# A change to a kernel

A Trainium2 kernel in raw Bass. Each change is traced through the code before it is run; then its result is given, and at the end why.

## The inputs

The reference program's inputs, by name, type and shape:

~~~text
L0_attn_x: float32 [8, 512, 128]
L0_attn_alpha: float32 []
L0_attn_Wq: float32 [128, 128]
L0_attn_bq: float32 [128]
L0_attn_Wk: float32 [128, 128]
L0_attn_bk: float32 [128]
L0_attn_Wv: float32 [128, 128]
L0_attn_bv: float32 [128]
L0_attn_W_o: float32 [16, 8, 8]
L0_attn_Wfc: float32 [128, 128]
L0_attn_bfc: float32 [128]
L0_ffn_router_w: float32 [8, 128]
L0_ffn_expert_bias: float32 [8]
L0_ffn_w1: float32 [8, 256, 128]
L0_ffn_w3: float32 [8, 256, 128]
L0_ffn_w2: float32 [8, 128, 256]
L0_ffn_sw1: float32 [2, 256, 128]
L0_ffn_sw3: float32 [2, 256, 128]
L0_ffn_sw2: float32 [2, 128, 256]
L1_attn_Wq: float32 [128, 128]
L1_attn_Wk: float32 [128, 128]
L1_attn_Wv: float32 [128, 128]
L1_attn_Wo: float32 [128, 128]
L1_ffn_w_g: float32 [8, 128]
L1_ffn_c_fc: float32 [8, 128, 512]
L1_ffn_c_proj: float32 [8, 512, 128]
~~~

## The kernel

This version passes the check below. Parts that the changes do not touch are left out, as marked.

~~~python
from contextlib import ExitStack
import concourse.bass as bass
from concourse import mybir
ALU = mybir.AluOpType
ACT = mybir.ActivationFunctionType
AX = mybir.AxisListType
F32 = mybir.dt.float32
F32R = mybir.dt.float32r
BF16 = mybir.dt.bfloat16
I32 = mybir.dt.int32
P = 128
B, S, D = 8, 512, 128
TOK = B * S
TPC = S // P
TILES = TOK // P
H, HD = 16, 8
E = 8
# ... lines 18 to 28 left out
FAR = float(2 ** 21)
def macaron(nc, x, alpha, w_qkv0, bias_rows0, wo0, wo0_t, wfc0, router0, expert_bias, up0, down0,
            w_qkv1, wo1, router1, up1, down1, out, stop_after=99):
    ctx = ExitStack()
    with ctx:
# ... lines 34 to 37 left out
        ps = ctx.enter_context(nc.psum_tensor("ps", [P, 8, 512], F32))
        X = sb("X", [P, TILES, D])
        XT = sb("XT", [P, TOK])
        dn1 = sb("dn1", [P, U1, HB1, D])
        ident = sb("ident", [P, P])
        ident_b = sb("ident_b", [P, P], BF16)
        before = sb("before", [P, P], BF16)
# ... lines 45 to 47 left out
        rw = [sb("rw0", [P, E]), sb("rw1", [P, E])]
# ... lines 49 to 59 left out
        xT_c = sb("xT_c", [P, S])
# ... lines 61 to 101 left out
        def tiles_of(c):
            return X[:, bass.ds(TPC * c, TPC), :]
        def norm_stats_vector(eng, s, i, c):
            eng.drain()
            for t in range(TPC):
                eng.bn_stats(bn[:, t, :], X[:, bass.ds(TPC * c + t, 1), :].rearrange("p a d -> p (a d)"))
            eng.drain()
            for t in range(TPC):
                eng.bn_aggr(mv[:, t, :], bn[:, t, :])
            eng.drain()
            eng.tensor_scalar(var_eps[:, :], mv[:, :, 1], EPS, None, ALU.add).then_inc(s["var_ready"], 1)
        def norm_apply_vector(eng, s, i, c):
            eng.wait_ge(s["rstd_ready"], i + 1)
            eng.wait_ge(s["tr_done"], i + 1)
            for t in range(TPC):
                last = eng.tensor_scalar(xn[:, t, :], X[:, bass.ds(TPC * c + t, 1), :].rearrange("p a d -> p (a d)"),
                                         mv[:, t, 0:1], rstd[:, t:t + 1], ALU.subtract, ALU.mult)
            last.then_inc(s["xn_ready"], 1)
        def norm_logits_vector(eng, s, i, c, lay, bank=7):
            eng.wait_ge(s["lg_done"], i + 1)
            lg = ps[:, bank, 0:TPC * E].rearrange("p (t e) -> p t e", e=E)
            dst = logits[:, bass.ds(TPC * c, TPC), :]
            eng.tensor_tensor(dst, lg, ebias[:, lay, :].unsqueeze(1).to_broadcast([P, TPC, E]),
                              ALU.add).then_inc(s["lg_copied"], 1)
        def norm_gpsimd(eng, s, i):
            eng.wait_ge(s["var_ready"], i + 1)
            eng.tensor_tensor(rstd[:, :], var_eps[:, :], half_neg[:, :], ALU.pow).then_inc(s["rstd_ready"], 1)
        def norm_turn_tensor(eng, s, i, bank=6):
# ... lines 130 to 134 left out
        def norm_logits_tensor(eng, s, i, lay, bank=7):
# ... lines 136 to 141 left out
        def norm_scalar(eng, s, i, c, lay, bank=6):
# ... lines 143 to 148 left out
            eng.sem_inc(s["tr_done"], 1)
        def norm_credits_scalar(eng, s):
            eng.sem_inc(s["xt_copied"], 2)
# ... lines 152 to 185 left out
        def ffn_tensor(eng, s, lay, XS, hl, yT, w_hi, w_lo, dn_hi, dn_lo, nxt):
            U, HB, G = ffn_shape(lay)
# ... lines 188 to 191 left out
            def up(c, p, done, j):
# ... lines 193 to 198 left out
                for g in range(G):
                    bank = (j * G + g) % 4
# ... lines 201 to 249 left out
        def gated_scalar(eng, s, h, hl, yT, nxt):
            U, HB, G = ffn_shape(0)
# ... lines 252 to 286 left out
        def squared_scalar(eng, s, h, hl, yT, nxt):
            U, HB, G = ffn_shape(1)
# ... lines 289 to 311 left out
        def add_y_vector(eng, s, c, p):
            eng.wait_ge(s["y_back"], c + 1)
            x_c = tiles_of(c - 1)
            eng.tensor_tensor(x_c, x_c, ps[:, 4 + p, :].rearrange("p (t d) -> p t d", d=D), ALU.add).then_inc(s["x_added"], 1)
# ... lines 316 to 324 left out
        def gated_vector(eng, s, h, hl, nxt):
            U, HB, G = ffn_shape(0)
# ... lines 327 to 350 left out
        def squared_vector(eng, s, h, hl, cwb, loads, nxt):
            U, HB, G = ffn_shape(1)
# ... lines 353 to 386 left out
        def gated_gpsimd(eng, s, XS, h, cwb, loads, nxt):
            U, HB, G = ffn_shape(0)
# ... lines 389 to 405 left out
        def squared_gpsimd(eng, s, XS, h, hl, nxt):
            U, HB, G = ffn_shape(1)
# ... lines 408 to 557 left out
        def tail_steps(s, lay, rows_of, on, oT, rden, bank=OUT):
            def turn_out_tensor(eng, n, t):
                eng.wait_ge(s["ot_copied"], TPC * n)
                eng.wait_ge(s["on_ready"], TPC * n + t)
                for g in range(4):
                    last = eng.transpose(ps[:, bank, g * P:(g + 1) * P], rows_of(t, g), ident[:, :])
                last.then_inc(s["on_tr"], 1)
            def divide_vector(eng, n, t):
                eng.wait_ge(s["on_tr"], TPC * n + t + 1)
                v = ps[:, bank, :].rearrange("p (h r) -> p h r", r=32)
                eng.reciprocal(rden, v[:, :, HD])
                eng.drain()
                eng.tensor_tensor(on[:, t, :].rearrange("p (h d) -> p h d", d=HD), v[:, :, 0:HD],
                                  rden.unsqueeze(2).to_broadcast([P, H, HD]), ALU.mult).then_inc(s["on_ready"], 1)
# ... lines 572 to 585 left out
            def residual_vector(eng, n, chunk):
                eng.wait_ge(s["o_done"], n)
                x_c = tiles_of(chunk)
# ... lines 589 to 610 left out
                s = sems["P"]
# ... lines 612 to 715 left out
        def ffn_phase(name, lay, nxt):
# ... lines 717 to 720 left out
            U, HB, G = ffn_shape(lay)
# ... lines 722 to 801 left out
        def attn0():
# ... lines 803 to 805 left out
            TURNED = 3 * TPC
# ... lines 807 to 812 left out
            with ExitStack() as st:
                def ab(n, shape, dt=F32):
                    return sb(f"{name}_{n}", shape, dt, st)
                QA = ab("QA", [P, 2, TPC, H, 32], F32R)
                KA = ab("KA", [P, TPC, H, 32], F32R)
                VA = ab("VA", [P, TPC, H, 32])
                QT = ab("QT", [P, 2, S], F32R)
                KT = ab("KT", [P, 4, S], F32R)
                KZ = ab("KZ", [P, 2, 4, S], F32R)
                QZ = ab("QZ", [P, 2, 4, S], F32R)
                OT = ab("OT", [P, 4, S])
                rden = ab("rden", [P, H])
                on, oT = xn, xT_c
# ... lines 826 to 836 left out
                pad_ready = sem("A0_pad_ready")
# ... lines 838 to 845 left out
                def body(block):
                    @block.gpsimd
                    def _(eng):
# ... lines 849 to 860 left out
                        def rows_q(k, p):
                            q3 = qs[:, 0].rearrange("p t (h d) -> p (t h) d", d=HD)
# ... lines 863 to 869 left out
                        def rows_k(k):
                            k3 = qs[:, 1].rearrange("p t (h d) -> p (t h) d", d=HD)
# ... lines 872 to 895 left out
                        def chunk(c, p, done):
                            turned = 2 + TURNED * c
                            norm_gpsimd(eng, s, c)
                            spread(turned, 1)
                            x_c = tiles_of(c)
# ... lines 901 to 919 left out
                    def _(eng):
# ... lines 921 to 958 left out
                        def chunk(c, p, done):
                            first = done == 0
                            for n in range(UNITS):
# ... lines 962 to 973 left out
                                if n % 4 == 2:
                                    if first and g == 0:
                                        eng.wait_ge(s["qk_tr"], number + 1)
                                        eng.sem_inc(s["taken"], 1)
# ... lines 978 to 1008 left out
                    def _(eng):
                        norm_credits_vector(eng, s, nxt)
                        eng.sem_inc(s["on_ready"], TPC)
# ... lines 1012 to 1031 left out
                        eng.wait_ge(pad_ready, 1)
# ... lines 1033 to 1050 left out
                        def take_q(k):
                            eng.wait_ge(s["pj_done"], 3 * k + 1)
                            if not (isinstance(k, int) and k == 0):
                                eng.wait_ge(s["asm_done"], 2 * k - 1)
                            eng.scalar_tensor_tensor(out=qs[:, 0],
# ... lines 1056 to 1058 left out
                                                     op0=ALU.mult, op1=ALU.add).then_inc(s["qs_ready"], 1)
                        def take_k(k):
                            eng.wait_ge(s["pj_done"], 3 * k + 2)
                            if not (isinstance(k, int) and k == 0):
                                eng.wait_ge(s["asm_done"], 2 * k)
                            eng.tensor_tensor(qs[:, 1], ps[:, SPARE, :].rearrange("p (t d) -> p t d", d=D),
                                              bk[:, :].unsqueeze(1).to_broadcast([P, TPC, D]),
                                              ALU.add).then_inc(s["qs_ready"], 1)
                        take_q(0)
                        take_k(0)
                        def maxima(c, p, n):
                            g, t = n // 4, n % 4
                            _, _, w0, w1 = window(t)
                            for i in range(2):
                                h = 2 * n + i
                                eng.wait_ge(s["sc_done"], c * HALVES + h + 1)
                                eng.sem_inc(s["half_begun"], 1)
# ... lines 1076 to 1081 left out
                        def chunk(c, p, done):
                            first = done == 0
# ... lines 1084 to 1112 left out
                    def _(eng):
                        norm_credits_tensor(eng, s)
                        eng.sem_inc(s["on_tr"], TPC)
# ... lines 1116 to 1122 left out
                        def turn(number, src, g):
                            eng.wait_ge(s["taken"], number)
                            for t in range(TPC):
                                last = eng.transpose(
                                    ps[:, TURN, t * P:(t + 1) * P],
                                    src[:, t, 4 * g:4 * g + 4, :].rearrange("p h r -> p (h r)").bitcast(F32),
                                    ident[:, :])
                            last.then_inc(s["qk_tr"], 1)
# ... lines 1131 to 1157 left out
                        def outputs(c, u):
# ... lines 1159 to 1164 left out
                            if m == 0 and not (isinstance(n, int) and n == 0):
                                eng.wait_ge(s["ot_copied"], TPC * c + g)
# ... lines 1167 to 1176 left out
                        eng.wait_ge(s["asm_done"], 2)
                        turn(0, KA, 0)
                        turn(1, QA[:, 0], 0)
                        def chunk(c, p, done):
                            first = done == 0
                            for n in range(UNITS):
# ... lines 1183 to 1196 left out
                                if n % 4 == 0:
                                    if g == 3:
                                        eng.wait_ge(s["asm_done"], 2 * (c + 2))
# ... lines 1200 to 1202 left out
                                if n % 4 == 2:
# ... lines 1204 to 1209 left out
                                    else:
                                        eng.wait_ge(s["taken"], number)
                                        eng.sem_inc(s["qk_tr"], 1)
# ... lines 1213 to 1217 left out
                                if n == 1:
                                    eng.wait_ge(s["qs_ready"], 2 * (c + 1))
                                    if done == 2:
                                        eng.wait_ge(s["x_added"], c - 1)
# ... lines 1222 to 1244 left out
                        for n in range(LAST):
# ... lines 1246 to 1251 left out
                            if n == 3:
                                eng.wait_ge(s["x_added"], B - 1)
# ... lines 1254 to 1261 left out
                        eng.wait_ge(s["x_added"], B)
# ... lines 1263 to 1266 left out
        def attn1():
# ... lines 1268 to 1271 left out
            GR = H // 2
            UR, YR = 4, 6
            SETS = H // 4
            PAIRS = H // 2
            ROWS = 6
            STEPS = 2 * H
            TURNS = 2 * GR
            EARLY = TURNS // 2
            VC = 16
            with ExitStack() as st:
                def ab(n, shape, dt=F32):
                    return sb(f"{name}_{n}", shape, dt, st)
# ... lines 1284 to 1289 stand in the diff
                OT = ab("OT", [P, SETS, S])
                Um = ab("U", [P, UR, TPC, S])
                Y = ab("Y", [P, YR - 2, TPC, S])
                sq = ab("sq", [P, S])
                nrm = ab("nrm", [P, 4, 2, TPC * H])
                sides = ab("sides", [P, 2, 2, TPC * H])
# ... lines 1296 to 1310 left out
                QA = up1_hi[:, :, :].rearrange("p u n -> p (u n)").rearrange("p (h r) -> p h r", r=64)
                KA = up1_lo[:, :, :].rearrange("p u n -> p (u n)").rearrange("p (h r) -> p h r", r=64)
                on = xn
                pad_ready = sem("A1_pad_ready")
                def rows_of_bank(bank):
                    return ps[:, bank, :].rearrange("p (h d) -> p h d", d=HD)
# ... lines 1317 to 1328 left out
                def gate(eng):
                    eng.tensor_tensor(gated[:, :], half_neg[:, 0:1], half_neg[:, 0:1], ALU.mult)
                    eng.drain()
                def load_rows_gpsimd(eng, c):
                    eng.wait_ge(s["k_done"], c + 1)
                    gate(eng)
                    eng.tensor_copy(xa[:, :], XT[:, bass.ds(((c + 1) % B) * S, S)]).then_inc(s["xa_ready"], 1)
                def load_values_gpsimd(eng, c, first):
                    if not first:
                        eng.wait_ge(s["lg_done"], c)
                        gate(eng)
                    eng.tensor_copy(xT_c[:, :], XT[:, bass.ds(c * S, S)]).then_inc(s["xv_ready"], 1)
                def take_q_vector(eng, k, bank):
                    eng.wait_ge(s["q_done"], k + 1)
                    q3 = rows_of_bank(bank)
                    eng.tensor_copy(QA[:, :, 0:16].rearrange("p h (a d) -> p h a d", d=HD),
                                    q3.unsqueeze(2).to_broadcast([P, TPC * H, 2, HD]))
                    eng.tensor_copy(sq[:, :], ps[:, bank, :])
                    eng.drain()
                    eng.tensor_tensor(sq[:, :], ps[:, bank, :], sq[:, :], ALU.mult)
                    eng.tensor_tensor(QA[:, :, 16:24], q3, QA[:, :, 0:8].bitcast(F32),
                                      ALU.subtract).then_inc(s["q_taken"], 1)
                    eng.drain()
                    eng.tensor_reduce(nrm[:, 0, 0], sq[:, :].rearrange("p (h d) -> p h d", d=HD), AX.X, ALU.add)
                    eng.drain()
                def take_k_vector(eng, k, bank):
                    eng.wait_ge(s["k_done"], k + 1)
                    k3 = rows_of_bank(bank)
                    eng.tensor_scalar(KA[:, :, 0:32].rearrange("p h (a r) -> p h a r", a=2)[:, :, :, 0:HD],
                                      k3.unsqueeze(2).to_broadcast([P, TPC * H, 2, HD]), -2.0, None, ALU.mult)
                    eng.tensor_copy(sq[:, :], ps[:, bank, :])
                    eng.drain()
                    eng.tensor_tensor(sq[:, :], ps[:, bank, :], sq[:, :], ALU.mult)
                    eng.scalar_tensor_tensor(out=KA[:, :, 8:16], in0=k3, scalar=-2.0, in1=KA[:, :, 0:8].bitcast(F32),
                                             op0=ALU.mult, op1=ALU.subtract).then_inc(s["k_taken"], 1)
                    eng.drain()
                    eng.tensor_reduce(nrm[:, 0, 1], sq[:, :].rearrange("p (h d) -> p h d", d=HD), AX.X, ALU.add)
                    eng.drain().then_inc(s["sums_ready"], 1)
                def take_v_vector(eng, k, bank):
                    eng.wait_ge(s["v_done"], k + 1)
                    eng.wait_ge(s["pvh_done"], k * PAIRS + 1)
                    eng.tensor_copy(VA[:, 0:TPC * H * VC].rearrange("p (h r) -> p h r", r=VC)[:, :, 0:HD],
                                    rows_of_bank(bank)).then_inc(s["v_taken"], 1)
                def column(a, j):
                    return a[:, :, j:j + 1].rearrange("p h r -> p (h r)")
                def sides_gpsimd(eng, k):
                    eng.wait_ge(s["sums_ready"], k + 1)
                    gate(eng)
                    eng.tensor_copy(column(QA, 24), nrm[:, 0, 0])
                    eng.tensor_copy(column(KA, 26), nrm[:, 0, 1])
                    eng.tensor_scalar(nrm[:, 1], nrm[:, 0], -1.0, 1.0, ALU.mult, ALU.add)
                    eng.drain()
                    eng.tensor_scalar(nrm[:, 2], nrm[:, 1], 0.0, None, ALU.is_equal)
                    eng.tensor_tensor(column(QA, 25), nrm[:, 0, 0], column(QA, 24).bitcast(F32), ALU.subtract)
                    eng.tensor_tensor(column(KA, 27), nrm[:, 0, 1], column(KA, 26).bitcast(F32), ALU.subtract)
                    eng.drain()
                    eng.tensor_tensor(nrm[:, 3], nrm[:, 1], nrm[:, 2], ALU.add)
                    eng.tensor_copy(column(QA, 40), nrm[:, 2, 0])
                    eng.drain().then_inc(s["sides_ready"], 1)
                    eng.tensor_scalar(column(QA, 38), nrm[:, 1, 0], 0.0, None, ALU.is_gt)
                    eng.tensor_scalar(column(QA, 39), nrm[:, 1, 0], 0.0, None, ALU.is_lt)
                    eng.tensor_scalar(column(KA, 38), nrm[:, 1, 1], 0.0, FAR, ALU.is_le, ALU.mult)
                    eng.tensor_scalar(column(KA, 39), nrm[:, 1, 1], 0.0, FAR, ALU.is_ge, ALU.mult)
# ... lines 1392 to 1402 stand in the diff
                    def signs(a):
                        return sides[:, :, a, :].rearrange("p n h -> p h n")
                    for part in (0, 1):
                        eng.tensor_copy(place(QA)[:, :, :, part], signs(0))
                    for part in (0, 2):
                        eng.tensor_copy(place(KA)[:, :, :, part], signs(1))
# ... lines 1409 to 1415 stand in the diff
                        last = eng.transpose(
                            ps[:, bank, t * P:(t + 1) * P],
                            src[:, t * H + 2 * g:t * H + 2 * g + 2, :].rearrange("p h r -> p (h r)").bitcast(F32),
                            ident[:, :])
                    last.then_inc(s["qk_tr"], 1)
                def turned_vector(eng, k, i, bank=ROWS):
# ... lines 1422 to 1429 stand in the diff
                    eng.tensor_copy(oT[:, :], ps[:, ROWS, :]).then_inc(s["oT_ready"], 1)
                def turn_norm_tensor(eng, n):
                    eng.wait_ge(s["xn_ready"], n + 1)
                    eng.wait_ge(s["x_added"], n)
                    for t in range(TPC):
                        last = eng.transpose(ps[:, ROWS, t * P:(t + 1) * P], xn[:, t, :], ident[:, :])
                    last.then_inc(s["tr_done"], 1)
                def add_back_vector(eng, n, chunk):
                    eng.wait_ge(s["o_done"], n)
                    eng.tensor_tensor(xa[:, :].rearrange("p (t d) -> p t d", d=D), tiles_of(chunk),
                                      ps[:, ROWS, :].rearrange("p (t d) -> p t d", d=D), ALU.add).then_inc(s["x_added"], 1)
                    eng.drain()
                    for t in range(TPC):
                        eng.bn_stats(bn[:, t, :], xa[:, t * D:(t + 1) * D])
                    eng.drain()
                    for t in range(TPC):
                        eng.bn_aggr(mv[:, t, :], bn[:, t, :])
                    eng.drain()
                    eng.tensor_scalar(var_eps[:, :], mv[:, :, 1], EPS, None, ALU.add).then_inc(s["var_ready"], 1)
                def apply_norm_gpsimd(eng, n, chunk):
                    norm_gpsimd(eng, s, n)
                    eng.drain()
                    for t in range(TPC):
                        eng.tensor_scalar(xn[:, t, :], xa[:, t * D:(t + 1) * D], mv[:, t, 0:1], rstd[:, t:t + 1],
                                          ALU.subtract, ALU.mult)
                    eng.drain().then_inc(s["xn_ready"], 1)
                    eng.tensor_copy(tiles_of(chunk), xa[:, :].rearrange("p (t d) -> p t d", d=D))
                    eng.drain()
                def copy_norm_vector(eng, n):
                    eng.wait_ge(s["tr_done"], n + 2)
                    eng.tensor_copy(xT_c[:, :], ps[:, ROWS, :]).then_inc(s["xt_copied"], 1)
                def keep_norm_gpsimd(eng, n, chunk):
                    eng.wait_ge(s["xt_copied"], n)
                    gate(eng)
                    eng.tensor_copy(XT[:, bass.ds(chunk * S, S)], xT_c[:, :])
                def score_tensor(eng, n):
                    eng.wait_ge(s["xt_copied"], n)
                    for t in range(TPC):
                        last = eng.matmul(ps[:, ROWS, t * E:(t + 1) * E], xT_c[:, t * P:(t + 1) * P],
                                          rw[nxt][:, :], start=True, stop=True)
                    last.then_inc(s["lg_done"], 1)
                def out_copy_vector(eng, c, g):
                    eng.wait_ge(s["pvh_done"], c * PAIRS + 2 * g + 3)
                    eng.tensor_copy(OT[:, g, :], ps[:, OUT, :]).then_inc(s["ot_copied"], 1)
                def body(block):
                    @block.gpsimd
                    def _(eng):
                        eng.tensor_copy(xa[:, :], XT[:, 0:S]).then_inc(s["xa_ready"], 1)
                        eng.memset(QA[:, :, 26:28].bitcast(F32), 1.0)
                        eng.memset(KA[:, :, 24:26].bitcast(F32), 1.0)
                        eng.memset(KA[:, :, 40:41].bitcast(F32), FAR)
                        eng.memset(VA[:, :], 0.0)
                        eng.drain()
                        eng.memset(VA[:, 0:TPC * H * VC].rearrange("p (h r) -> p h r", r=VC)[:, :, HD:HD + 1], 1.0)
                        eng.drain().then_inc(pad_ready, 1)
# ... lines 1485 to 1491 stand in the diff
                            load_rows_gpsimd(eng, c)
                            load_values_gpsimd(eng, c, first)
                            for h in range(0, 4):
                                add(c, m, h)
                            sides_gpsimd(eng, c + 1)
                            for h in range(4, 8):
                                add(c, m, h)
                            assemble_gpsimd(eng, c + 1)
                            if not first:
                                apply_norm_gpsimd(eng, c, last_chunk(c))
                            for h in range(8, H):
                                add(c, m, h)
# ... lines 1504 to 1522 stand in the diff
                                    y = y_two(m, h) if joined else flat(y_slot(m, h))
                                    u = u_two(h) if joined else flat(Um[:, h % UR])
                                    if not first or h >= YR:
                                        eng.wait_ge(s["pvh_done"], c * PAIRS + h // 2 - 1)
                                    eng.wait_ge(s["u_ready"], c * STEPS + TPC * (h // 2 + 1))
                                    eng.activation(y, u, ACT.Sqrt, bias=1.0)
                                    eng.activation(u, u, ACT.Sqrt).then_inc(s["s_ready"], 2 if joined else 1)
                                eng.preload_act_table_set("natural_log_exp_and_others")
                                for h in (h0, h0 + 2):
                                    y = y_two(m, h)
                                    eng.wait_ge(s["t_ready"], c * H + h + 2 + UR)
                                    eng.activation(y, y, ACT.Ln)
                                    eng.drain()
                                    eng.activation(y, y, ACT.Exp, scale=-2.0).then_inc(s["y_exp"], 2)
                        main(0, 0, True)
                        main(1, 1, False)
# ... lines 1539 to 1544 stand in the diff
                        norm_credits_vector(eng, s, nxt)
                        eng.sem_inc(s["lg_copied"], 1)
                        eng.sem_inc(s["var_ready"], 1)
                        eng.sem_inc(s["xn_ready"], 1)
                        eng.sem_inc(s["on_ready"], TPC)
                        def main(c, m, first):
                            tail = not first
                            before_c = last_chunk(c)
                            def relu(n):
                                pair, kt = n // TPC, n % TPC
                                if kt == 0:
                                    eng.wait_ge(s["t_ready"], c * H + 2 * pair + 2)
                                eng.wait_ge(s["d_done"], c * STEPS + n + 1)
                                eng.tensor_scalar(u_step(n), d_pair(n), 0.0, None, ALU.max).then_inc(s["dp_vector"], 1)
                            def scale(n):
                                eng.wait_ge(s["g_done"], c * STEPS + n + 1)
                                eng.wait_ge(s["dp_vector"], c * STEPS + n + 1)
                                u = u_step(n)
                                eng.scalar_tensor_tensor(out=u, in0=g_pair(), scalar=CLAMP, in1=u, op0=ALU.min,
                                                         op1=ALU.mult).then_inc(s["u_ready"], 1)
                            def burst(g, after):
                                n0 = 8 * g
                                relu(n0)
                                for i in range(8):
                                    if i < 7:
# ... lines 1570 to 1579 stand in the diff
                            burst(0, after0)
                            take_q_vector(eng, c + 1, 6)
                            take_k_vector(eng, c + 1, 4)
                            take_v_vector(eng, c, 5)
                            if tail:
# ... lines 1585 to 1598 left out
                            for i in range(4):
                                turned_vector(eng, c + 1, i, WINDOW_BANKS[i])
                            def after3(i):
                                if i < 4:
                                    turned_vector(eng, c + 1, 4 + i)
                                if i == 3:
                                    out_copy_vector(eng, c, 1)
                                if tail and i == 4:
                                    copy_norm_vector(eng, c)
# ... lines 1608 to 1618 stand in the diff
                            for i in range(TURN):
                                main(TURN * k + (i + 2), (i + 2) % TURN, False)
# ... lines 1621 to 1631 stand in the diff
                        norm_credits_tensor(eng, s)
                        eng.sem_inc(s["tr_done"], 1)
                        eng.sem_inc(s["lg_done"], 1)
                        eng.sem_inc(s["on_tr"], TPC)
                        eng.sem_inc(s["pvh_done"], 1)
                        def outputs(c, m, pair, kts):
                            if kts[0] == 0:
                                eng.wait_ge(s["y_exp"], c * H + 2 * pair + 2)
                                if pair == 0:
                                    eng.wait_ge(s["v_taken"], c + 1)
                                if pair % 2 == 0:
                                    eng.wait_ge(s["ot_copied"], c * SETS + pair // 2)
# ... lines 1644 to 1651 left out
                        def main(c, m, first):
                            before_m = (m + TURN - 1) % TURN
                            def difference(n):
                                pair, kt = n // TPC, n % TPC
                                if kt == 0:
                                    eng.wait_ge(s["turned"], c * TURNS + 2 * pair + 2)
                                if not (first and n < 2):
                                    eng.wait_ge(s["dp_vector"], c * STEPS + n - 1)
# ... lines 1660 to 1664 left out
                            def factor(n):
                                pair, kt = n // TPC, n % TPC
                                if not (first and n == 0):
                                    eng.wait_ge(s["u_ready"], c * STEPS + n)
# ... lines 1669 to 1683 left out
                            def turn(k, i):
                                eng.wait_ge(s["turned"], k * TURNS + i)
                                turn_tensor(eng, k, i)
                            def turn_four(k, i0):
                                for i in range(3):
                                    turn_tensor(eng, k, i0 + i, WINDOW_BANKS[i])
                                eng.wait_ge(s["turned"], k * TURNS + i0 + 1)
                                turn_tensor(eng, k, i0 + 3, WINDOW_BANKS[3])
                            def pair_in_burst(n, m, pair, i):
                                if i in (4, 5):
                                    outputs(n, m, pair, (i - 4,))
# ... lines 1695 to 1712 stand in the diff
                            eng.wait_ge(s["turned"], (c + 1) * TURNS)
                            eng.wait_ge(s["xa_ready"], c + 2)
                            project_rows_tensor(eng, xa, 0, 6, "q_done")
                            eng.wait_ge(s["u_ready"], c * STEPS + 8)
                            project_rows_tensor(eng, xa, 1, 4, "k_done")
                            eng.wait_ge(s["xv_ready"], c + 1)
                            project_rows_tensor(eng, xT_c, 2, 5, "v_done")
                            if not first:
                                outputs(c - 1, before_m, 7, (0, 1, 2, 3))
                            eng.wait_ge(s["q_taken"], c + 2)
                            eng.wait_ge(s["k_taken"], c + 2)
# ... lines 1724 to 1739 left out
                            eng.wait_ge(s["asm_done"], c + 2)
                            if not first:
                                eng.wait_ge(s["x_added"], c)
                            eng.wait_ge(s["u_ready"], c * STEPS + 24)
                            turn_four(c + 1, 0)
                            outputs(c, m, 3, (0, 1, 2, 3))
                            eng.wait_ge(s["turned"], (c + 1) * TURNS + 4)
                            def after3(i):
                                if i < 4:
                                    turn(c + 1, 4 + i)
                                if not first and i == 4:
                                    eng.wait_ge(s["turned"], (c + 1) * TURNS + EARLY)
                                    turn_norm_tensor(eng, c)
                                if not first and i == 5:
                                    score_tensor(eng, c)
                                pair_in_burst(c, m, 4, i)
                            burst(3, after3)
# ... lines 1757 to 1769 stand in the diff
                            for i in range(TURN):
                                main(TURN * k + (i + 2), (i + 2) % TURN, False)
                        for pair in range(5, PAIRS):
# ... lines 1773 to 1784 stand in the diff
                  ("F0b", lambda: ffn_phase("F0b", 0, 1)), ("F1a", lambda: ffn_phase("F1a", 1, None)),
                  ("A1", lambda: attn1()), ("F1b", lambda: ffn_phase("F1b", 1, "end"))]
        for n, (name, f) in enumerate(phases):
            if n >= stop_after:
# ... lines 1789 to 1792 left out
                up1_hi = sb("up1_hi", [P, U1, HID1], F32R)
# ... lines 1794 to 1796 left out
        with nc.Block() as block:
            @block.sync
            def _(eng):
                eng.wait_ge(bar, ENGINES * state["bar"])
                eng.dma_start(out, X[:, :, :]).then_inc(stored, 16)
# ... lines 1802 to 1842 left out
~~~

## The check

Each version is built for the chip and then run in the instruction-level simulator with its race detector on. The run must end, and the outputs must be finite and agree with the reference within bounds. A version can fail by a data race, a semaphore race, a deadlock, NaN or inf, wrong values, a read of memory that it has not written, or a refusal by the build. The simulator fills memory that was never written with NaN and refuses most reads of bytes that still belong to an earlier tile.

## Change 1, to the kernel above

~~~diff
--- before.py
+++ after.py
@@ -1284,6 +1284,7 @@
                 oT = ab("oT", [P, S])
                 xa = ab("xa", [P, S])
                 rden = ab("rden", [P, H])
+                rden_4 = ab("rden_4", [P, TPC, H])
                 VA = ab("VA", [P, (TPC * H + 1) * VC])
                 QT = ab("QT", [P, GR, S], F32R)
                 KT = ab("KT", [P, GR, S], F32R)
@@ -1392,11 +1393,62 @@
                 def recip_vector(eng, k):
                     eng.wait_ge(s["sides_ready"], k + 1)
                     eng.reciprocal(nrm[:, 2], nrm[:, 3]).then_inc(s["recip_ready"], 1)
+                def first_rows_vector(eng):
+                    eng.wait_ge(s["q_done"], 1)
+                    q3, k3 = rows_of_bank(6), rows_of_bank(7)
+                    eng.tensor_copy(QA[:, :, 0:16].rearrange("p h (a d) -> p h a d", d=HD),
+                                    q3.unsqueeze(2).to_broadcast([P, TPC * H, 2, HD]))
+                    eng.drain()
+                    eng.tensor_tensor(QA[:, :, 16:24], q3, QA[:, :, 0:8].bitcast(F32),
+                                      ALU.subtract).then_inc(s["q_taken"], 1)
+                    eng.wait_ge(s["s_ready"], 1)
+                    eng.tensor_scalar(KA[:, :, 0:32].rearrange("p h (a r) -> p h a r", a=2)[:, :, :, 0:HD],
+                                      k3.unsqueeze(2).to_broadcast([P, TPC * H, 2, HD]), -2.0, None, ALU.mult)
+                    eng.drain()
+                    eng.scalar_tensor_tensor(out=KA[:, :, 8:16], in0=k3, scalar=-2.0, in1=KA[:, :, 0:8].bitcast(F32),
+                                             op0=ALU.mult, op1=ALU.subtract).then_inc(s["k_taken"], 1)
+                    eng.tensor_reduce(nrm[:, 0, 1], oT[:, :].rearrange("p (h d) -> p h d", d=HD), AX.X, ALU.add)
+                    eng.wait_ge(s["s_ready"], 2)
+                    eng.tensor_reduce(nrm[:, 0, 0], sq[:, :].rearrange("p (h d) -> p h d", d=HD), AX.X, ALU.add)
+                    eng.drain()
+                    eng.tensor_scalar(nrm[:, 1], nrm[:, 0], -1.0, 1.0, ALU.mult, ALU.add)
+                    eng.drain().then_inc(s["sums_ready"], 1)
+                    eng.tensor_scalar(nrm[:, 2], nrm[:, 1], 0.0, None, ALU.is_equal)
+                    eng.drain()
+                    eng.tensor_tensor(nrm[:, 3], nrm[:, 1], nrm[:, 2], ALU.add)
+                    eng.wait_ge(pad_ready, 1)
+                    eng.tensor_copy(column(QA, 40), nrm[:, 2, 0])
+                    eng.drain()
+                    eng.reciprocal(nrm[:, 2], nrm[:, 3]).then_inc(s["recip_ready"], 1)
+                    eng.drain()
+                    assemble(eng)
+                    eng.wait_ge(s["sides_ready"], 1)
+                    eng.sem_inc(s["asm_done"], 1)
+                def first_sides_gpsimd(eng):
+                    eng.wait_ge(s["sums_ready"], 1)
+                    gate(eng)
+                    eng.tensor_copy(column(QA, 24), nrm[:, 0, 0])
+                    eng.tensor_copy(column(KA, 26), nrm[:, 0, 1])
+                    eng.tensor_scalar(column(QA, 38), nrm[:, 1, 0], 0.0, None, ALU.is_gt)
+                    eng.tensor_scalar(column(QA, 39), nrm[:, 1, 0], 0.0, None, ALU.is_lt)
+                    eng.tensor_scalar(column(KA, 38), nrm[:, 1, 1], 0.0, FAR, ALU.is_le, ALU.mult)
+                    eng.tensor_scalar(column(KA, 39), nrm[:, 1, 1], 0.0, FAR, ALU.is_ge, ALU.mult)
+                    eng.tensor_tensor(column(QA, 25), nrm[:, 0, 0], column(QA, 24).bitcast(F32), ALU.subtract)
+                    eng.tensor_tensor(column(KA, 27), nrm[:, 0, 1], column(KA, 26).bitcast(F32), ALU.subtract)
+                    eng.drain().then_inc(s["sides_ready"], 1)
+                def first_squares_scalar(eng):
+                    eng.wait_ge(s["k_done"], 1)
+                    eng.activation(oT[:, :], ps[:, 7, :], ACT.Square).then_inc(s["s_ready"], 1)
+                    eng.wait_ge(s["q_taken"], 1)
+                    eng.activation(sq[:, :], ps[:, 6, :], ACT.Square).then_inc(s["s_ready"], 1)
                 def place(a):
                     return a[:, :, 32:38].rearrange("p h (n r) -> p h n r", r=3)
                 def assemble_gpsimd(eng, k):
                     eng.wait_ge(s["recip_ready"], k + 1)
                     gate(eng)
+                    assemble(eng)
+                    eng.drain().then_inc(s["asm_done"], 1)
+                def assemble(eng):
                     eng.tensor_scalar(sides[:, 0], nrm[:, 2], 0.0, None, ALU.max)
                     eng.tensor_scalar(sides[:, 1], nrm[:, 2], -1.0, 0.0, ALU.mult, ALU.max)
                     eng.drain()
@@ -1409,7 +1461,7 @@
                     eng.drain()
                     eng.tensor_tensor(place(QA)[:, :, :, 2], signs(0), place(QA)[:, :, :, 0].bitcast(F32), ALU.subtract)
                     eng.tensor_tensor(place(KA)[:, :, :, 1], signs(1), place(KA)[:, :, :, 0].bitcast(F32), ALU.subtract)
-                    eng.drain().then_inc(s["asm_done"], 1)
+                    eng.drain()
                 def turn_tensor(eng, k, i, bank=ROWS):
                     g, src = i // 2, (QA, KA)[i % 2]
                     for t in range(TPC):
@@ -1422,8 +1474,12 @@
                     eng.wait_ge(s["qk_tr"], k * TURNS + i + 1)
                     eng.tensor_copy((QT, KT)[i % 2][:, i // 2, :], ps[:, bank, :]).then_inc(s["turned"], 1)
                 WINDOW_BANKS = (6, 4, 5, 6)
-                def early_bank(i):
-                    return (i + 2) % 6
+                def first_bank(i):
+                    return 4 + i if i < 4 else 6 + i % 2
+                def turned_scalar(eng, i, bank):
+                    eng.wait_ge(s["qk_tr"], i + 1)
+                    eng.wait_ge(s["turned"], i)
+                    eng.activation((QT, KT)[i % 2][:, i // 2, :], ps[:, bank, :], ACT.Copy).then_inc(s["turned"], 1)
                 (turn_out_tensor, divide_vector, turn_back_tensor, _, project_out_tensor, _) = tail_steps(s, lay, lambda t, g: OT[:, g, t * P:(t + 1) * P], on, oT, rden[:, :], ROWS)
                 def copy_back_vector(eng, n):
                     eng.wait_ge(s["oT_tr"], n)
@@ -1485,7 +1541,7 @@
                         eng.sem_inc(s["t_ready"], UR)
                         eng.sem_inc(s["rstd_ready"], 1)
                         def add(c, m, h):
-                            eng.wait_ge(s["s_ready"], c * H + h + 1)
+                            eng.wait_ge(s["s_ready"], c * H + h + 3)
                             eng.tensor_tensor(flat(y_slot(m, h)), flat(y_slot(m, h)), flat(Um[:, h % UR]),
                                               ALU.add).then_inc(s["t_ready"], 1)
                         def main(c, m, first):
@@ -1504,19 +1560,23 @@
                             if not first:
                                 keep_norm_gpsimd(eng, c, last_chunk(c))
                                 eng.drain()
-                        sides_gpsimd(eng, 0)
-                        assemble_gpsimd(eng, 0)
+                        first_sides_gpsimd(eng)
                         main(0, 0, True)
                         main(1, 1, False)
                         with eng.Fori(0, (B - 2) // TURN) as k:
                             for i in range(TURN):
                                 main(TURN * k + (i + 2), (i + 2) % TURN, False)
-                        apply_norm_gpsimd(eng, B, B - 1)
-                        keep_norm_gpsimd(eng, B, B - 1)
+                        norm_gpsimd(eng, s, B)
                         barrier(eng, b0)
                     @block.scalar
                     def _(eng):
                         def main(c, m, first):
+                            if first:
+                                first_squares_scalar(eng)
+                                for i in (1, 3):
+                                    turned_scalar(eng, i, first_bank(i))
+                                for i in range(4, 12):
+                                    turned_scalar(eng, i, first_bank(i))
                             for h0 in range(0, H, 4):
                                 for h in (h0, h0 + 1, h0 + 2):
                                     joined = h == h0 + 2
@@ -1539,6 +1599,9 @@
                         with eng.Fori(0, (B - 2) // TURN) as k:
                             for i in range(TURN):
                                 main(TURN * k + (i + 2), (i + 2) % TURN, False)
+                        eng.wait_ge(s["tr_done"], B + 2)
+                        eng.activation(xT_c[:, :], ps[:, ROWS, :], ACT.Copy).then_inc(s["xt_copied"], 1)
+                        eng.activation(XT[:, (B - 1) * S:B * S], ps[:, ROWS, :], ACT.Copy)
                         barrier(eng, b0)
                     @block.vector
                     def _(eng):
@@ -1570,10 +1633,15 @@
                                         relu(n0 + i + 1)
                                     scale(n0 + i)
                                     after(i)
-                            for i in range(4):
-                                turned_vector(eng, c, EARLY + i, WINDOW_BANKS[i])
+                            if not first:
+                                for i in range(4):
+                                    turned_vector(eng, c, EARLY + i, WINDOW_BANKS[i])
                             def after0(i):
-                                if i < 4:
+                                if first and i in (4, 5):
+                                    for n in (4 + 2 * i, 5 + 2 * i):
+                                        eng.wait_ge(s["turned"], n)
+                                        turned_vector(eng, 0, n, first_bank(n))
+                                if not first and i < 4:
                                     turned_vector(eng, c, EARLY + 4 + i)
                                 if tail and i == 3:
                                     out_copy_vector(eng, c - 1, 2)
@@ -1608,11 +1676,10 @@
                                 if tail and i == 5:
                                     norm_logits_vector(eng, s, c, before_c, nxt, ROWS)
                             burst(3, after3)
-                        take_q_vector(eng, 0, 6)
-                        take_k_vector(eng, 0, 7)
-                        recip_vector(eng, 0)
-                        for i in range(EARLY):
-                            turned_vector(eng, 0, i, early_bank(i))
+                        first_rows_vector(eng)
+                        for i in (0, 2):
+                            eng.wait_ge(s["turned"], i)
+                            turned_vector(eng, 0, i, first_bank(i))
                         main(0, 0, True)
                         main(1, 1, False)
                         with eng.Fori(0, (B - 2) // TURN) as k:
@@ -1621,11 +1688,21 @@
                         out_copy_vector(eng, B - 1, 2)
                         out_copy_vector(eng, B - 1, 3)
                         for t in range(TPC):
-                            divide_vector(eng, B, t)
+                            eng.wait_ge(s["on_tr"], TPC * B + t + 1)
+                            v = ps[:, t, :].rearrange("p (h r) -> p h r", r=32)
+                            eng.reciprocal(rden_4[:, t, :], v[:, :, HD])
+                            eng.drain()
+                            eng.tensor_tensor(on[:, t, :].rearrange("p (h d) -> p h d", d=HD), v[:, :, 0:HD],
+                                              rden_4[:, t, :].unsqueeze(2).to_broadcast([P, H, HD]),
+                                              ALU.mult).then_inc(s["on_ready"], 1)
                         copy_back_vector(eng, B)
-                        add_back_vector(eng, B, B - 1)
-                        copy_norm_vector(eng, B)
-                        norm_logits_vector(eng, s, B, B - 1, nxt, ROWS)
+                        eng.wait_ge(s["o_done"], B)
+                        x_c = tiles_of(B - 1)
+                        eng.tensor_tensor(x_c, x_c, ps[:, ROWS, :].rearrange("p (t d) -> p t d", d=D),
+                                          ALU.add).then_inc(s["x_added"], 1)
+                        norm_stats_vector(eng, s, B, B - 1)
+                        norm_apply_vector(eng, s, B, B - 1)
+                        norm_logits_vector(eng, s, B, B - 1, nxt, 0)
                         barrier(eng, b0)
                     @block.tensor
                     def _(eng):
@@ -1695,18 +1772,23 @@
                                 if i == 6:
                                     outputs(n, m, pair, (2, 3))
                             ahead(0)
-                            eng.wait_ge(s["turned"], c * TURNS + EARLY)
-                            if not first:
+                            if first:
+                                eng.wait_ge(s["turned"], 2)
+                            else:
+                                eng.wait_ge(s["turned"], c * TURNS + EARLY)
                                 eng.wait_ge(s["lg_copied"], c + 1)
                                 eng.wait_ge(s["u_ready"], c * STEPS)
-                            turn_four(c, EARLY)
-                            if not first:
+                                turn_four(c, EARLY)
                                 outputs(c - 1, before_m, 5, (0, 1, 2, 3))
-                            eng.wait_ge(s["turned"], c * TURNS + EARLY + 4)
+                                eng.wait_ge(s["turned"], c * TURNS + EARLY + 4)
                             def after0(i):
-                                if i < 4:
-                                    turn(c, EARLY + 4 + i)
+                                if first and i < 6:
+                                    for n in (4 + 2 * i, 5 + 2 * i):
+                                        eng.wait_ge(s["turned"], n - 1)
+                                        turn_tensor(eng, 0, n, first_bank(n))
                                 if not first:
+                                    if i < 4:
+                                        turn(c, EARLY + 4 + i)
                                     pair_in_burst(c - 1, before_m, 6, i)
                             burst(0, after0)
                             ahead(1)
@@ -1757,13 +1839,9 @@
                         eng.wait_ge(s["xa_ready"], 1)
                         project_rows_tensor(eng, xa, 0, 6, "q_done")
                         project_rows_tensor(eng, xa, 1, 7, "k_done")
-                        eng.wait_ge(pad_ready, 1)
                         eng.wait_ge(s["asm_done"], 1)
-                        for i in range(EARLY):
-                            if i >= 6:
-                                eng.wait_ge(s["turned"], i - 5)
-                            turn_tensor(eng, 0, i, early_bank(i))
-                        eng.wait_ge(s["turned"], EARLY)
+                        for i in range(4):
+                            turn_tensor(eng, 0, i, first_bank(i))
                         main(0, 0, True)
                         main(1, 1, False)
                         with eng.Fori(0, (B - 2) // TURN) as k:
@@ -1773,12 +1851,20 @@
                             outputs(B - 1, (B - 1) % TURN, pair, (0, 1, 2, 3))
                         eng.wait_ge(s["turned"], B * TURNS + EARLY)
                         eng.wait_ge(s["lg_copied"], B + 1)
+                        eng.wait_ge(s["dp_vector"], B * STEPS)
+                        eng.wait_ge(s["ot_copied"], SETS * B)
                         for t in range(TPC):
-                            turn_out_tensor(eng, B, t)
+                            for g in range(4):
+                                last = eng.transpose(ps[:, t, g * P:(g + 1) * P], OT[:, g, t * P:(t + 1) * P], ident[:, :])
+                            last.then_inc(s["on_tr"], 1)
                         turn_back_tensor(eng, B)
                         project_out_tensor(eng, B)
                         turn_norm_tensor(eng, B)
-                        score_tensor(eng, B)
+                        eng.wait_ge(s["xt_copied"], B)
+                        for t in range(TPC):
+                            last = eng.matmul(ps[:, 0, t * E:(t + 1) * E], xT_c[:, t * P:(t + 1) * P], rw[nxt][:, :],
+                                              start=True, stop=True)
+                        last.then_inc(s["lg_done"], 1)
                         barrier(eng, b0)
                 run(name, body)
         phases = [("F0a", lambda: ffn_phase("F0a", 0, None)), ("A0", lambda: attn0()),
~~~

### Trace

1. Hunks in order.
- New tile `rden_4` [P,4,16] F32, 256 bytes per partition.
- New helpers `first_rows_vector`, `first_sides_gpsimd`, `first_squares_scalar`. They touch QA, KA, nrm, oT, sq, banks 6 and 7, and `s_ready`, `sums_ready`, `recip_ready`, `sides_ready`, `asm_done`.
- `assemble` is split from `assemble_gpsimd`; its tail is a plain drain.
- `early_bank` becomes `first_bank`: 0..3 give 4..7, later ones 6 + i%2. `turned_scalar` is new.
- `add` waits `s_ready` at +3 instead of +1.
- The gpsimd prologue and epilogue shrink. Scalar gains a prologue and an epilogue.
- Vector: `after0`, the prologue and the tail change (banks 0..3, `norm_stats_vector`, `norm_apply_vector`, logits bank 0).
- Tensor: the start of main, `after0`, the prologue and the tail change.

2. Prologue, `s_ready`. `first_squares_scalar` adds 1 and 1, so every later count is shifted by 2. `add` for c=0, h=0 waits 0+0+3 = 3, which is two squares plus one Sqrt. For c=1, h=0 it waits 19 = 2+16+1. Other readers of `s_ready` are only `add` and the two vector waits (1, 2), in the printed lines. The count agrees.

3. Squares against vector on banks 6 and 7. Scalar waits `k_done`≥1, then reads bank 7 while vector, after `q_done`≥1, reads bank 6. Vector touches bank 7 only after `s_ready`≥1, which rides on the bank 7 activation. Scalar reads bank 6 only after `q_taken`≥1, set by the last vector read of bank 6. Meanwhile tensor projects K into bank 7 while vector reads bank 6; different banks. Vector's `s_ready`≥1 implies `k_done`≥1. Is `q_taken` credited at the start? Main tensor waits `q_taken` c+2 = 2 at c=0, met by this take and `take_q_vector(1)`, so no credit. The order closes at `eng.wait_ge(s["q_taken"], 1)`.

4. oT and sq. oT is written by scalar before `s_ready` 1 and reduced by vector after it. oT's next writer is `copy_back_vector`, on vector. sq is rewritten by `take_q_vector`, on vector, after drains. Both close.

5. nrm. Vector writes nrm[0,1] and nrm[0,0], drains, writes nrm[1], drains with `sums_ready` 1. gpsimd then reads nrm[0] and nrm[1]. Vector writes nrm[2] and nrm[3] only, which gpsimd's first sides do not read. Next sums: `take_q_vector(1)` writes nrm[0,0], and that vector instruction follows the vector wait `sides_ready`≥1 in `first_rows_vector`. Ordered.

6. QA and KA columns. gpsimd memsets QA 26:28, KA 24:26 and KA 40, then drains into `pad_ready`. Vector writes QA 0:24 and KA 0:32 by parts: the KA view `0:32 ... [:, :, :, 0:HD]` has a=2, r=16, so columns 0:8 and 16:24, disjoint from 24:26. Vector writes QA 40 and, in `assemble`, columns 32:38; gpsimd writes QA 24, 25, 38, 39 and KA 26, 27, 38, 39. Disjoint. `assemble` writes `sides` on vector; the next `sides` writer is gpsimd's `assemble_gpsimd(1)`, after `recip_ready`≥2, incremented by vector later. The gpsimd reads of column 24 following its copy have five instructions between and no drain, on gpsimd itself. Before the change a drain stood there: `column(QA, 24)` copied, drain, then subtract. Here: copy 24, copy 26, four `tensor_scalar`s, then the subtract that reads column 24 with no drain.

7. Is that a race? Same engine, gpsimd. The Trainium skill's GPSIMD page says completion does not hold back the next Pool instruction, and asks for a wait when a different core wrote the bytes. Here each core reads its own partitions, and each core runs its instructions in order, so the bytes come from the same core. Does the detector accept it? The passing `sides_gpsimd` places `eng.drain()` between `tensor_copy(column(QA, 24), ...)` and the subtract, and between the nrm[1] write and its read. Elsewhere on gpsimd the printed code always drains before a dependent read: `gate`, `apply_norm_gpsimd`, the VA memsets. `load_rows_gpsimd` shows `gate` writing `gated` and draining. That marks the drain as what this code uses for same-engine order, but it does not show that the detector counts intervening instructions. For VectorE, the skill says one intervening op removes a stale read as measured, while a semaphore is the rule. The question remains open as a candidate for B.

8. The same on vector in `first_rows_vector`. `tensor_copy` QA, drain, subtract reading QA 0:8: fine. `scalar_tensor_tensor` KA after a drain. nrm[0,1] and nrm[0,0] reduces, drain, nrm[1], drain, nrm[2], drain, nrm[3]. `eng.tensor_copy(column(QA, 40), nrm[:, 2, 0])` reads nrm[2] written before the drain ahead of nrm[3]; drain; then reciprocal overwrites nrm[2]; drain; assemble. Every dependence is drained here, which makes the missing gpsimd drain stand out.

9. `asm_done`. Vector's `assemble` ends with `eng.drain()`, then waits `sides_ready`≥1, then `sem_inc(asm_done, 1)`. Engine work is drained before. Tensor waits `asm_done`≥1 and transposes QA and KA. Vector's earlier wait `pad_ready` covers the memsets. Later `assemble_gpsimd` drains twice, then increments to 2. Two engines increment one semaphore; the gpsimd increment follows `recip_ready`≥2, after vector's increment, so the order holds.

10. Prologue transposes. `turn_tensor(0, i, 4+i)` for i=0..3 write banks 4..7; banks 6 and 7 were last read by squares and vector before `asm_done` (vector passed `s_ready`≥2). Evacuation: vector 0 (bank 4), scalar 1 (bank 5), vector 2 (bank 6), scalar 3 (bank 7). `turned` is chained: vector waits 0, scalar 1, vector 2, scalar 3. Then tensor's main: `ahead(0)` is hidden in part, then `turned`≥2; `difference` waits `turned` 2·0+2 = 2. Scalar's i=4..11 wait `qk_tr`≥i+1 and `turned`≥i.

11. `after0` on tensor, first: i=0 gives n=4, 5; i=5 gives n=14, 15. Turn n into bank 6+n%2 waits `turned`≥n-1, so turn n-2 in the same bank is evacuated: n=4 waits 3, meaning 0, 1, 2 done (bank 6 free). n=5 waits 4, meaning bank 7's turn 3 done. `difference` of pair 1 (n=4) needs `turned`≥4; pair 2 needs 6. Vector evacuates 12..15 in `after0` at i=4 (12, 13) and i=5 (14, 15): `4+2*4`=12, 13 and 14, 15. Each waits `turned`≥n.

12. Deadlock check in burst 0. Tensor's `after0(4)` issues 12 after `turned`≥11 and 13 after `turned`≥12, which needs scalar's 11 (scalar is free running) and, for n=14, `turned`≥13, vector's 12. Vector reaches its `after0(4)` after `scale(4)`, which needs `g_done` for step 4 and `relu(5)` needs `d_done` 6. Tensor's burst body is hidden; tensor's `after0(4)` turn 13 waits `turned`≥12, meaning indexes 0..11 done. Turn 14 in `after0(5)` needs index 12 by vector, issued after vector `scale(4)`; tensor has by then issued factor 4. Vector's `after0(5)` follows `scale(5)`, whose factor precedes tensor's `after0(5)` in the matching order. Vector then waits `turned`≥14 and `qk_tr`≥15, the latter met by tensor's n=14. No cycle visible, given the hidden order. Scalar's Sqrt work comes only after its index 11, which needs tensor's `after0(3)`. Vector's `relu` for pair 1 waits `t_ready`≥4, credited by `UR` = 4. Relu for n=8.. is burst 1, pair 2 with 6 wanted, which needs `add`; that follows scalar. Fine.

13. Banks in the first trip. d pairs use banks 0..3 or so, `g_pair` banks 4/5, hidden. Bank 4's turn 0 and bank 5's turn 1 are evacuated by `turned`≥2, the wait before the factor. Tensor waits `turned`≥2 after `ahead(0)`. `project_rows_tensor` into 6 follows `turned`≥16.

14. Tail. Gpsimd only runs `norm_gpsimd(eng, s, B)`, waiting `var_ready`≥B+1 = 9. `var_ready` is credited 1 and incremented by `add_back_vector` for n=1..7, reaching 8; `norm_stats_vector` makes 9. `rstd_ready` credit 1 plus 7 plus 1 = 9; vector's apply waits B+1 = 9, and `tr_done`≥9: credits 1 (tensor) plus hidden `norm_credits` ones; `copy_norm_vector` waits n+2, so at n=7 9 exist, the last wait being satisfied. `xn_ready` credit 1 +7, then apply makes 9; `turn_norm_tensor(B)` waits 9. `x_added`≥8 is met. `tr_done` becomes 10 = B+2, which scalar awaits.

15. Scalar's end: xT_c copy into `xt_copied`, then XT write. `xt_copied`: B wanted, n-th copy counted. XT's last slice formerly written by gpsimd from xT_c. tiles_of(B-1) is written in place on vector; X's earlier gpsimd copies are of other chunks. xn holds `on`, read by turn_back before `o_done`; vector waits `o_done`≥B before the apply. Bank 6: scalar's second activation reads bank 6 while tensor scores in bank 0. Disjoint.

16. Banks 0..3 in the tail: tensor waits `dp_vector`≥B·32, so d pairs are read; `ot_copied`≥32 frees OT; logits in bank 0 follow `on_tr` reads by vector through the `on_ready` chain. Legal on all engines. `rden_4` is read after its drain.

17. Back to step 7. The gpsimd pair is the only dependence without a drain. Four `tensor_scalar` ops and a copy separate column 24's write from its read, and one copy fewer for column 26. The cores are in order over their own partitions, and the GPSIMD page states no pipeline hazard of that kind. The wrapper calls one kernel after another, yet a write still queued towards SBUF could be overtaken by a read; the skill's completion text distinguishes pushed from landed. So it is undecided by the pages, but the wide spacing looks chosen.

18. Forecast. The counts, banks and chains all agree. The riskiest new access is gpsimd's read of `column(QA, 24).bitcast(F32)` without a drain after its write; five intervening instructions and per-core order support it, while no line closes it fully. A data race there would be the first fault. A pass is somewhat more likely than that race.

Verdict before the run: it passes the check (chance of passing: 57 in 100).

### Result

The version failed with a data race.

~~~text
RaceCondition: Single-core race (core 0)
READ(up1_hi) without proper synchronization with prior op WRITE(up1_hi) which is Pool instruction #856, but this READ is only synchronized with Pool instructions through #855.
Prior Instruction I-14037 :  PL TensorCopy out=[dt.float32r@up1_hi_set+24:[[4096, 128], [64, 64]]] in=[dt.float32@A1_nrm_set:[[512, 128], [1, 64]]] 
Current Instruction I-14043 :  PL TensorTensor out=[dt.float32r@up1_hi_set+25:[[4096, 128], [64, 64]]] in=[dt.float32@A1_nrm_set:[[512, 128], [1, 64]], dt.float32@up1_hi_set+24:[[4096, 128], [64, 64]]] op=AluOpType.subtract 
~~~

## Trying a fix

Step 6 located this missing drain, and step 18 named the race. Pool instruction #856 is the copy into `column(QA, 24)`; I-14043 is the subtract into column 25 that reads it. `column(KA, 26)` has the same slip. One `eng.drain()` before both subtracts supplies the order.

~~~diff
--- before.py
+++ after.py
@@ -1434,4 +1434,5 @@
                     eng.tensor_scalar(column(KA, 38), nrm[:, 1, 1], 0.0, FAR, ALU.is_le, ALU.mult)
                     eng.tensor_scalar(column(KA, 39), nrm[:, 1, 1], 0.0, FAR, ALU.is_ge, ALU.mult)
+                    eng.drain()
                     eng.tensor_tensor(column(QA, 25), nrm[:, 0, 0], column(QA, 24).bitcast(F32), ALU.subtract)
                     eng.tensor_tensor(column(KA, 27), nrm[:, 0, 1], column(KA, 26).bitcast(F32), ALU.subtract)
~~~

The drain waits for both copies, so neither subtract can read column 24 or 26 too early. It changes no count and takes no space, and it waits on no other engine, so it adds no deadlock. What remains is a second fault that the first one hid, in the chained `turned` counts, the shared `s_ready` or the rewritten tail; the printed lines show each of these ordered, but several bodies are left out. Chance of passing: 84 in 100.

The patched version passed the check.

The run confirms that one `eng.drain()` before the two subtracts ends the reported race, and that nothing behind it fails the check. The patched version was not run on a chip. The column 26 pair was not tested alone. The patch keeps every part of the change; it gives up only the Pool overlap between the subtracts and the instructions before them, the four `tensor_scalar`s included, whose results the subtracts do not read.

## Why change 1 failed

Program order on Pool does not count as order for the checker: a read of what an earlier Pool instruction wrote needs a drain or a semaphore wait between them, and intervening instructions do not supply it. The message shows this. Before the change, the `eng.drain()` after `nrm[:, 1]` is written in `sides_gpsimd` protected both columns.

Chip harm is unclear. Both operands cover the same 128 partitions, so each core reads what it wrote itself; the Trainium skill's GPSIMD page warns about bytes that a different core wrote, and tells data pushed by a Q7 from data landed in SBUF.

The trace in hindsight. Steps 6 and 7 found the missing drain and left it open; steps 17 and 18 then discounted it. "the wide spacing looks chosen" treated five intervening instructions as order, with no printed line to support that on Pool. The VectorE remark in step 7, that one intervening op removes a stale read, is a chip measurement of another engine and says nothing of the checker. The printed `sides_gpsimd` had the answer, and step 7 itself noted that the printed gpsimd code drains before dependent reads.

Step 17 names both columns, but its "one copy fewer for column 26" miscounts: the subtract into QA 25 also stands before KA 26 is read, so five instructions lie between there too. Step 7 lists `gate` and the VA memsets as drains before a dependent read, but nothing printed reads `gated`, and the second memset writes VA and does not read it; `apply_norm_gpsimd` and `sides_gpsimd` are printed examples of such a read. Step 16's "frees OT" is also wrong: `ot_copied` rises when `out_copy_vector` has written OT, so the wait shows that OT is filled before the transposes read it. Step 6's list of gpsimd columns holds, as do the `s_ready` counts in step 2 and the turn numbers in step 11.

To carry over. When a Pool routine is split or reordered, list each pair where one instruction reads what an earlier Pool instruction wrote, and require a drain or semaphore wait between them.
